# A change to a kernel

A Trainium2 kernel in raw Bass. Each change is traced through the code before it is run; then its result is given, and at the end why.

## The inputs

From the reference program:

~~~python
kernel_name = 'mk_perceiver_d1_seqx_r4_6d8b02'
~~~

The reference program's inputs, by name, type and shape:

~~~text
x: float32 [4, 256, 256]
ctx_768: float32 [4, 4096, 192]
L0_xattn_Wq: float32 [256, 256]
L0_xattn_bq: float32 [256]
L0_xattn_Wk: float32 [192, 256]
L0_xattn_bk: float32 [256]
L0_xattn_Wv: float32 [192, 256]
L0_xattn_bv: float32 [256]
L0_xattn_Wo: float32 [256, 256]
L0_xattn_bo: float32 [256]
L0_attn_Wk: float32 [256, 256]
L0_attn_Wq: float32 [256, 256]
L0_attn_Wv: float32 [256, 256]
L0_attn_Wo: float32 [256, 256]
L0_attn_bo: float32 [256]
L0_attn_kln_g: float32 [16]
L0_attn_kln_b: float32 [16]
L0_attn_qln_g: float32 [16]
L0_attn_qln_b: float32 [16]
L0_ffn_slot_init: float32 [64, 256]
L0_ffn_w1: float32 [512, 128]
L0_ffn_b1: float32 [128]
L0_ffn_w2: float32 [128, 64]
L0_ffn_b2: float32 [64]
L0_ffn_tau: float32 [1]
L0_ffn_Wih: float32 [768, 256]
L0_ffn_Whh: float32 [768, 256]
L0_ffn_bih: float32 [768]
L0_ffn_bhh: float32 [768]
L0_ffn_wq: float32 [256, 64]
L0_ffn_bq: float32 [64]
L0_ffn_wk: float32 [256, 64]
L0_ffn_bk: float32 [64]
L0_ffn_wv: float32 [256, 256]
L0_ffn_bv: float32 [256]
L0_ffn_ln_g: float32 [256]
L0_ffn_ln_b: float32 [256]
L0_ffn_wvp: float32 [256, 256]
L0_ffn_bvp: float32 [256]
L0_ffn_wo: float32 [256, 256]
L0_ffn_bo: float32 [256]
~~~

## The kernel

This version passes the check below. Parts that the changes do not touch are left out, as marked.

~~~python
from contextlib import ExitStack
import concourse.bass as bass
from concourse import mybir
ALU = mybir.AluOpType
ACT = mybir.ActivationFunctionType
F32 = mybir.dt.float32
BF16 = mybir.dt.bfloat16
I32 = mybir.dt.int32
AX = mybir.AxisListType
P = 128
B, T, D = 4, 256, 256
S, C = 4096, 192
H = 16
DH = D // H
VW = DH + 1
NT = B * T // P
QT = T // P
C2 = C - P
# ... lines 19 to 24 stand in the diff
LD = 12
AHEAD = UQ + LD
NP = 11 * UQ + 48 + AHEAD
RB = 12
# ... lines 29 to 35 left out
def build(nc, a, out):
    with ExitStack() as ctx:
# ... lines 38 to 49 left out
        kps = psum("kps")
        banks.close()
        setA, setB = psum("setA", 4), psum("setB", 4)
        x_sb = sb("x_sb", [P, NT, D])
        xn = sb("xn", [P, NT, D])
# ... lines 55 to 60 left out
        prob = sb("prob", [P, 8, 512])
# ... lines 62 to 70 left out
        ctx4 = sb("ctx4", [P, 4, 2, CH])
        wk = sb("wk", [P, 2, D])
        wv = sb("wv", [P, 2, D])
# ... lines 74 to 76 left out
        bk2 = sb("bk2", [P, 2])
# ... lines 78 to 80 left out
        kres = kraw[:, 1536:2560].rearrange("p (n g t) -> p n g t", n=2, g=2)
# ... lines 82 to 85 left out
        def parts_of(c):
            if c >= KLEAD or c % 8 < 2:
                return kparts[:, c % 2, :, :, :]
            return kspare[:, c % 2, :, :, :] if c % 8 < 4 else kprob[:, c % 8 - 4, :, :, :]
# ... lines 90 to 111 left out
        identb = sb("identb", [P, P], BF16)
        shrow = sb("shrow", [P, P], BF16)
        negclip = sb("negclip", [P, 1])
        epsc = sb("epsc", [P, 1])
        onescol = sb("onescol", [P, 1])
# ... lines 117 to 123 stand in the diff
        slotT = wqflat[:, 0:256].rearrange("p (c s) -> p c s", c=2)
        slots = wqflat[:, 256:512]
# ... lines 126 to 134 left out
        bias = {}
        at = 0
        for name, n in (("L0_ffn_b1", FH), ("L0_ffn_bq", QS), ("L0_ffn_bk", QS), ("L0_ffn_bv", D)):
            bias[name] = brow[0:1, at:at + n]
# ... lines 139 to 149 left out
        free_v = v_raw[:, 8704:16896]
        v2e = free_v[:, 0:2048].rearrange("p (t d) -> p t d", t=NT)
# ... lines 152 to 158 stand in the diff
        shT = low_vh[:, 1024:2048]
        sel = cflat[:, 1344:1600].bitcast(BF16).rearrange("p (r k) -> p r k", r=4)
# ... lines 161 to 170 left out
        gate_bias = xn[:, 0:6, :].rearrange("p t d -> p (t d)").rearrange("p (n w) -> p n w", n=2)
# ... lines 172 to 218 left out
        consts, rest_set, bqs_set = sem("consts"), sem("rest_set"), sem("bqs_set")
# ... lines 220 to 223 left out
        rows_set, ones_set, vcol_set = sem("rows_set"), sem("ones_set"), sem("vcol_set")
        ctx_in = [sem(f"ctx_in{n}") for n in range(4)]
        k_ps, k_1, k_r, k_2, k_3 = (sem(f"k_{n}") for n in ("ps", "1", "res", "2", "3"))
# ... lines 227 to 231 left out
        m_row, m_clip, m_1, m_res, m_2, m_3 = (sem(f"m_{n}") for n in ("row", "clip", "1", "res", "2", "3"))
# ... lines 233 to 246 left out
        v2_zero, a_ps, a_max, a_part, sel_set, shT_ps, shT_out, a_exp, p_used, o2_rc, o2_out = (
            sem(f"a_{n}") for n in ("zero", "ps", "max", "part", "sel", "shT_ps", "shT_out", "exp", "p_used",
# ... lines 249 to 267 left out
        def ctx_sem(c):
            for first, n, count in ((16, 0, 0), (12, 1, 64), (8, 0, 64), (4, 3, 32), (2, 2, 32), (1, 1, 32), (0, 0, 32)):
                if c >= first and c < 16:
# ... lines 271 to 277 stand in the diff
            if c < KLEAD:
                return (kscr_w + spare_w)[c % 8], 32 * (c // 8 + 1)
            return kscr_w[c % 2], 32 * (3 + (c - KLEAD) // 2 + 1)
        def fill(m):
# ... lines 282 to 284 left out
        def bank_of_max(n):
            return mxb[n % 2] if n < NP else (mxb[0], mxb[1], kps)[(n - NP) % 3]
        def block_in(n):
            return stacks_in[n % 4], 64 * (n // 4 + 1)
        def k_job(q, k):
            c = KLEAD + 4 * q + k // 2
            return c if k % 2 == 0 and c < NCH else None
        def v_job(q, k):
# ... lines 293 to 302 stand in the diff
                if parted(q, k) is not None:
                    parted_at[q, k] = len(parted_at)
        def parts_ready(q, k):
            return part_step, 7 + 6 * (parted_at[q, k] + 1)
        @block.sync
        def _(sp):
            early = v_raw[:, 0:8704].rearrange("p (c w) -> p c w", w=544)
            def load_early(first, end, n):
                sp.dma_start(early[:, first:end, 0:CH],
                             a["ctxT"][first:end, 0:P, :].rearrange("c p t -> p c t")).then_inc(ctx_in[n], 16)
                sp.dma_start(early[0:C2, first:end, CH:2 * CH],
                             a["ctxT"][first:end, P:C, :].rearrange("c p t -> p c t")).then_inc(ctx_in[n], 16)
# ... lines 315 to 322 left out
            def load_ctx(slot, c):
                sp.dma_start(ctx4[:, slot, 0, :], a["ctxT"][c, 0:P, :]).then_inc(ctx_in[slot], 16)
                sp.dma_start(ctx4[0:C2, slot, 1, :], a["ctxT"][c, P:C, :]).then_inc(ctx_in[slot], 16)
            def load_parted(slot, c):
                sp.dma_start(ctx4[:, slot, 0, :], a["ctxT"][c, 0:P, :]).then_inc(ctx_in[slot], 16)
                for half in (slice(0, C2), slice(C2, P)):
                    sp.dma_start(ctx4[half, slot, 1, :], a["ctxT"][c, P:C, :]).then_inc(ctx_in[slot], 16)
            def write_k(c):
                sp.wait_ge(k_3, c + 1)
                for g in range(2):
                    sp.dma_start(kscr[g * P:(g + 1) * P, :, c * CH:(c + 1) * CH],
                                 parts_of(c)[:, g, :, :]).then_inc(written(c)[0], 16)
# ... lines 335 to 342 left out
            def load_block(n):
                q, k = n // 8, n % 8
                b, r0 = q // 4, 64 * (q % 4)
                for c in (16 * b + 2 * k, 16 * b + 2 * k + 1):
                    sp.wait_ge(*written(c))
                src = kscr[r0:r0 + 64, :, b * S + k * 512:b * S + (k + 1) * 512]
                cols = slice(n % RB * 512, n % RB * 512 + 512)
                done = block_in(n)[0]
# ... lines 351 to 356 left out
            def load_q(q):
                b, r0, to = q // 4, 64 * (q % 4), 4 * (q % 3)
                cols = slice(b * T, (b + 1) * T)
# ... lines 360 to 362 left out
                sp.dma_start(qst[0:48, to:to + 4, :],
                             qscr1[r0:r0 + 64, :, cols].rearrange("(j d) r t -> (d r) j t", j=4)).then_inc(qst_in, 16)
                for n, scr in enumerate((qscr2, qscr2, qscr3)):
                    sp.dma_start(qst[48 + 16 * n:64 + 16 * n, to:to + 4, :],
                                 scr[r0:r0 + 64, cols].rearrange("(j d) t -> d j t", j=4)).then_inc(qst_in, 16)
            sp.dma_start(wk[:, 0, :], a["L0_xattn_Wk"][0:P, :]).then_inc(w_in, 16)
            load_early(0, 1, 0)
            sp.dma_start(wk[0:C2, 1, :], a["L0_xattn_Wk"][P:C, :]).then_inc(w_in, 16)
            sp.dma_start(wk[C2:C2 + 1, 1, :], a["L0_xattn_bk"].rearrange("(o n) -> o n", o=1)).then_inc(w_in, 16)
# ... lines 372 to 387 left out
            for c in range(16, KLEAD):
                slot = late_slot[c]
                sp.wait_ge(ctx_in[slot], ctx_sem(c)[1] - 32)
                load_ctx(slot, c)
# ... lines 392 to 400 left out
            load_q(2)
            for n, name in enumerate(("L0_xattn_bo", "L0_attn_bo", "L0_ffn_bo")):
# ... lines 403 to 413 stand in the diff
                    if 8 * q + k + RB < 8 * NQ:
                        load_block(8 * q + k + RB)
                    if k == 0 and 3 <= q + 2 < NQ:
                        load_q(q + 2)
                    if k % 2 == 1 and k_job(q, k - 1) is not None:
# ... lines 419 to 425 stand in the diff
                        sp.wait_ge(v_ps, c + 1)
                        load_parted(2 + c % 2, c + 2)
# ... lines 428 to 445 left out
                    if q == 12 and k == 2:
                        for c in (NCH - 2, NCH - 1):
                            sp.wait_ge(*written(c))
                        for name, row in bias.items():
                            sp.dma_start(row, a[name].rearrange("(o n) -> o n", o=1)).then_inc(rows_in, 16)
# ... lines 451 to 464 left out
        def _(pool):
# ... lines 466 to 468 left out
            pool.affine_select(out=ident[:, :], in_=ident[:, :], compare_op=ALU.not_equal, fill=1.0, base=0,
                               pattern=[[-1, P]], channel_multiplier=1).then_inc(consts, 1)
            early = v_raw[:, 0:8704].rearrange("p (c w) -> p c w", w=544)
            pool.wait_ge(consts, 3)
            pool.memset(early[C2:C2 + 1, 3:16, CH:2 * CH], 1.0).then_inc(consts, 1)
            pool.wait_ge(consts, 4)
            pool.memset(ctx4[C2:C2 + 1, :, 1, :], 1.0).then_inc(consts, 1)
            pool.wait_ge(consts, 5)
            pool.memset(identb[:, :], 0.0).then_inc(consts, 1)
            pool.memset(negclip[:, :], -CLIP).then_inc(consts, 1)
            pool.wait_ge(consts, 7)
# ... lines 480 to 486 stand in the diff
                                   ALU.subtract).then_inc(k_3, 1)
            def q_split(b):
                cols = slice(b * T, (b + 1) * T)
                pool.wait_ge(q_full, 2 * (b + 1))
                pool.tensor_copy(q1[:, :, cols], q_sb[:, :, cols]).then_inc(q_1, 1)
                pool.wait_ge(q_1, b + 1)
                pool.tensor_tensor(qres[:, :, cols], q_sb[:, :, cols], q1[:, :, cols], ALU.subtract).then_inc(q_r1, 1)
                pool.wait_ge(q_r1, b + 1)
                pool.tensor_copy(q2[:, :, cols], qres[:, :, cols]).then_inc(q_2, 1)
                pool.wait_ge(q_2, b + 1)
                pool.tensor_tensor(q3[:, :, cols], qres[:, :, cols], q2[:, :, cols], ALU.subtract).then_inc(q_3, 1)
            def add_bias(k):
                pool.wait_ge(ln_xn, NT * (k + 1))
                for n in range(4):
                    xs = x_sb[:, 2 * n:2 * n + 2, :]
                    pool.tensor_tensor(xs, xs, bo[:, k, :].unsqueeze(1).to_broadcast([P, 2, D]),
                                       ALU.add).then_inc(x_bias, 1)
# ... lines 504 to 515 left out
            pool.tensor_tensor(w_raw[low_rows, :, :], w_raw[low_rows, :, :], w_p[low_rows, :, 0, :],
                               ALU.subtract).then_inc(part_step, 1)
            pool.wait_ge(part_step, 3)
            pool.tensor_tensor(w_raw[high_rows, :, :], w_raw[high_rows, :, :], w_p[high_rows, :, 1, :],
                               ALU.subtract).then_inc(part_step, 1)
# ... lines 521 to 525 left out
            pool.tensor_tensor(w_p[high_rows, :, 0, :], w_raw[high_rows, :, :], w_mid[high_rows, :, :],
                               ALU.subtract).then_inc(part_step, 1)
            pool.wait_ge(part_step, 7)
            def ctx_split(q, k):
                if k > 7:
                    q, k = q + 1, k - 8
                if q == NQ or parted(q, k) is None:
                    return
                c, m = parted(q, k), k % 2
                raw, to = ctx4[:, 2 * m + c % 2, 1, :], ctx_p[:, m, c % 2, :, :]
                before = 7 + 6 * parted_at[q, k]
                pool.wait_ge(*(v_ctx_sem(c) if m else k_ctx_sem(c)))
                pool.tensor_copy(to[:, 0, :], raw).then_inc(part_step, 1)
                pool.wait_ge(part_step, before + 1)
                pool.tensor_copy(to[low_rows, 1, :], raw[low_rows, :]).then_inc(part_step, 1)
                pool.wait_ge(part_step, before + 2)
                pool.tensor_tensor(raw, raw, to[:, 0, :], ALU.subtract).then_inc(part_step, 1)
                pool.wait_ge(part_step, before + 3)
                pool.tensor_copy(to[high_rows, 1, :], raw[high_rows, :]).then_inc(part_step, 1)
                pool.wait_ge(part_step, before + 4)
                pool.tensor_copy(to[low_rows, 2, :], raw[low_rows, :]).then_inc(part_step, 1)
                pool.wait_ge(part_step, before + 5)
                pool.tensor_tensor(to[high_rows, 2, :], raw[high_rows, :], to[high_rows, 1, :],
# ... lines 549 to 558 stand in the diff
            pool.memset(v4[:, 32:64, :, DH:VW], 1.0).then_inc(vcol_set, 1)
            def clip(n):
# ... lines 561 to 568 left out
                pool.tensor_tensor(p, p, bound, ALU.subtract).then_inc(clip_step, 1)
# ... lines 570 to 572 left out
                pool.tensor_tensor(p, p, bound, ALU.add).then_inc(clip_done, 1)
            for q in range(NQ):
                pool.wait_ge(flag_set, q + 1)
                clipping = pool.value_load(flag[0:1, 0:1])
                with pool.If(clipping != 0):
                    for t in range(UQ):
                        if t % 8 == 0:
                            ctx_split(q, t // 8 + 2)
                        clip(q * UQ + t)
                        if t % 16 == 14 and k_job(q, t // 16 * 2) is not None:
                            k_split(k_job(q, t // 16 * 2))
                with pool.Else():
                    pool.sem_inc(clip_step, 3 * UQ)
                    pool.sem_inc(clip_done, UQ)
                    for k in range(8):
                        ctx_split(q, k + 2)
                        if k % 2 == 0 and k_job(q, k) is not None:
                            k_split(k_job(q, k))
                if q == 0:
                    pool.wait_ge(bo_in, 48)
# ... lines 593 to 599 stand in the diff
                    pool.memset(causal, 0.0).then_inc(rest_set, 1)
                    pool.memset(halfones[:, :, :], 0.0).then_inc(rest_set, 1)
                    pool.memset(apart, 0.0).then_inc(rest_set, 1)
                    pool.wait_ge(rest_set, 6)
                    for n in range(2):
                        pool.memset(apart[n * SL:(n + 1) * SL, (1 - n) * SL:(2 - n) * SL], -1e30).then_inc(rest_set, 1)
                        pool.wait_ge(rest_set, 7 + n)
                    for e in range(2):
                        pool.memset(halfones[:, e, e * DH:(e + 1) * DH], 1.0).then_inc(rest_set, 1)
                    for n, (rep, width, base) in enumerate(((8, DH, 0), (4, 2 * DH, 0), (4, 2 * DH, DH))):
                        pool.affine_select(out=spread[:, n, :].rearrange("d (r c) -> d r c", r=rep),
# ... lines 611 to 621 stand in the diff
                            pool.wait_ge(sel_set, 1 + 3 * j + part)
                            pool.affine_select(out=sel, in_=sel, compare_op=ALU.not_equal, fill=1.0,
                                               base=-(32 * j + part), pattern=[[-3, 4], [0, P]],
                                               channel_multiplier=1).then_inc(sel_set, 1)
# ... lines 626 to 629 left out
            pool.wait_ge(xnT_ps, 8)
            pool.wait_ge(ln_xn, 2 * NT)
# ... lines 632 to 637 stand in the diff
            pool.tensor_tensor(lexp, lexp, lsum[:, :, 1:2].to_broadcast([P, NT, SL]), ALU.mult).then_inc(l_sum, 1)
        @block.scalar
        def _(act):
# ... lines 641 to 644 left out
            act.dma_start(wv[:, 0, :], a["L0_xattn_Wv"][0:P, :]).then_inc(wv_in, 16)
            act.dma_start(wv[0:C2, 1, :], a["L0_xattn_Wv"][P:C, :]).then_inc(wv_in, 16)
            def deviation(first, end):
                act.wait_ge(ln_ag, end)
                act.activation(rstd[:, first:end, 0], mv[:, first:end, 1], ACT.Sqrt, bias=epsc[:, :]).then_inc(ln_sq, 1)
# ... lines 650 to 653 left out
            def queries(b):
                act.wait_ge(bqs_set, 1)
                act.wait_ge(q_ps, b + 1)
                for g in range(2):
                    act.activation(q_sb[:, g, b * T:(b + 1) * T], misc[:, g * T:(g + 1) * T], ACT.Identity,
                                   bias=bqs[:, g:g + 1], scale=DH ** -0.5).then_inc(q_full, 1)
            def k_first(c):
# ... lines 661 to 674 stand in the diff
                    act.wait_ge(qscr_w, 256)
                if c >= 32:
# ... lines 677 to 684 left out
            def low_bound(q, pair):
                act.wait_ge(low_ps, 2 * q + pair + 1)
                wait(act, clip_done, UQ * q)
                act.activation(low[:, 2 * pair:2 * pair + 2, :], misc[:, :].rearrange("p (j t) -> p j t", j=2),
                               ACT.Exp, bias=negclip[:, :]).then_inc(low_set, 1)
# ... lines 690 to 694 left out
            def load_early(first, end, n):
                act.wait_ge(ctx_in[n], 32)
                act.dma_start(early[:, first:end, 0:CH],
                              a["ctxT"][first:end, 0:P, :].rearrange("c p t -> p c t")).then_inc(ctx_in[n], 16)
                act.dma_start(early[0:C2, first:end, CH:2 * CH],
                              a["ctxT"][first:end, P:C, :].rearrange("c p t -> p c t")).then_inc(ctx_in[n], 16)
            def load_first(n):
                act.wait_ge(*written(2 * n))
                act.wait_ge(*written(2 * n + 1))
                src = kscr[0:64, :, n * 512:(n + 1) * 512]
                cols = slice(n * 512, n * 512 + 512)
                done = block_in(n)[0]
                if n >= 4:
                    act.wait_ge(done, 64)
                act.dma_start(kst[0:48, :, cols], src.rearrange("(j d) r t -> (d r) j t", j=4)).then_inc(done, 16)
                for m, r in enumerate((0, 1, 0)):
                    act.dma_start(kst[48 + 16 * m:64 + 16 * m, :, cols],
                                  src[:, r:r + 1, :].rearrange("(j d) r t -> (d r) j t", j=4)).then_inc(done, 16)
# ... lines 713 to 760 left out
            for n in range(NU):
# ... lines 762 to 765 left out
                act.activation(exps(n), st[n % 3][:, :], ACT.Exp).then_inc(exp_done, 1)
                if t == 2:
                    low_bound(q, 0)
                if t == 4 and q > 0:
# ... lines 770 to 778 stand in the diff
                        v_copy(kps, c)
                if t == 60 and q + 1 < NQ:
# ... lines 781 to 783 left out
            def root(k, half):
                act.wait_ge(ln_ag, NT * k + half.stop)
                act.activation(rstd[:, half, 0], mv[:, half, 1], ACT.Sqrt, bias=epsc[:, :]).then_inc(ln_sq, 1)
# ... lines 787 to 801 left out
            def values_out(n):
                act.wait_ge(v2_ps, n + 1)
                act.wait_ge(v2_zero, 2)
# ... lines 805 to 824 left out
            for m in range(4):
                act.wait_ge(kqT_ps, 2 * m + 2)
                for e in range(2):
                    act.activation((qeT, qoT)[e][:, :, m * T:(m + 1) * T],
                                   (acc, kps, st[1], mxb[0])[m][:, :].rearrange("p (g t) -> p g t", g=2), ACT.Identity,
                                   bias=gbp[:, 1 + e, 1:2], scale=gbp[:, 1 + e, 0:1]).then_inc(qT_out, 1)
            act.wait_ge(sel_set, 14)
            def shift_turned(b):
                at = (setB[:, 0:2, 3 * P:4 * P], setA[:, 2:4, 3 * P:4 * P])[b // 3]
                act.wait_ge(a_max, 8 * b + 14) if b < 3 else act.wait_ge(shT_ps, 1)
                act.activation(shT[:, b * T:(b + 1) * T].rearrange("p (n q) -> p n q", n=2), at,
                               ACT.Copy).then_inc(shT_out, 1)
            for b in range(3):
# ... lines 838 to 846 stand in the diff
            root(2, slice(6, NT))
            for n in range(2):
# ... lines 849 to 851 left out
            for n in range(2):
                act.wait_ge(h_ps, n + 1)
                act.activation(hT[:, n * 512:(n + 1) * 512], (mxb[1], acc)[n][:, :], ACT.Gelu,
                               bias=cvec[:, :]).then_inc(h_out, 1)
            act.wait_ge(l_sub, 1)
            act.activation(e8, e8, ACT.Exp).then_inc(l_exp, 1)
            act.wait_ge(l_sub, 2)
            act.activation(lexp, lsub, ACT.Exp).then_inc(l_exp, 1)
# ... lines 860 to 872 left out
            act.activation(att, att, ACT.Exp).then_inc(c_exp, 1)
            act.wait_ge(ln_ag, 3 * NT + 2)
            act.activation(rstd[:, 0:2, 0], mv[:, 0:2, 1], ACT.Sqrt, bias=epsc[:, :]).then_inc(ln_sq, 1)
# ... lines 876 to 879 left out
        def _(dve):
            early = v_raw[:, 0:8704].rearrange("p (c w) -> p c w", w=544)
            dve.memset(early[C2:C2 + 1, 0:3, CH:2 * CH], 1.0).then_inc(rows_set, 1)
            dve.memset(kst[96:99, 0, 0:512], 1.0).then_inc(ones_set, 1)
            dve.memset(shrow[:, :], 0.0).then_inc(rows_set, 1)
# ... lines 885 to 901 stand in the diff
                for j in range(first, end):
                    dve.wait_ge(ln_st, j + 1)
                    dve.bn_aggr(mv[:, j, :], stats[:, j, :]).then_inc(ln_ag, 1)
            def norm_scale(first, end, n):
# ... lines 906 to 908 left out
                for j in range(first, end):
                    dve.tensor_scalar(xn[:, j, :], x_sb[:, j, :], mv[:, j, 0:1], rstd[:, j, 1:2],
                                      ALU.subtract, ALU.mult).then_inc(ln_xn, 1)
# ... lines 912 to 925 left out
            def shift_step(q, t):
# ... lines 927 to 938 left out
                elif t == 55:
                    dve.wait_ge(m_1, q + 1)
                    dve.scalar_tensor_tensor(sres[:, :, :], shift[:, :, :], -1.0, sparts[:, :, :, 0],
                                             ALU.mult, ALU.subtract).then_inc(m_res, 1)
# ... lines 943 to 974 left out
            done = misc[:, 0:T].rearrange("p (n j d) -> p n j d", n=QT, j=4)
# ... lines 976 to 1008 left out
            for m in range(AHEAD):
# ... lines 1010 to 1013 left out
                if m % 2 == 0 and 4 <= m < 16:
                    j = m // 2
                    dve.wait_ge(ln_rc, 2)
                    dve.tensor_scalar(xn[:, j, :], x_sb[:, j, :], mv[:, j, 0:1], rstd[:, j, 1:2],
                                      ALU.subtract, ALU.mult).then_inc(ln_xn, 1)
# ... lines 1019 to 1025 left out
            def add_norm(k, banks):
                def add(n):
# ... lines 1028 to 1030 left out
                    dve.tensor_tensor(xs, xs, banks[n][:, :], ALU.add).then_inc(x_new, 1)
# ... lines 1032 to 1038 left out
            add = add_norm(0, (mxb[0], mxb[1], kps, acc))
            def turned_out(n):
# ... lines 1041 to 1044 left out
                for c in range(2):
                    done = dve.tensor_scalar(xnT[:, c, n * T:(n + 1) * T],
                                             (mxb[0], mxb[1], kps, mxb[1])[n][:, c * T:(c + 1) * T], bv2[:, c:c + 1],
                                             None, ALU.add)
                done.then_inc(xnT_dve, 1)
            def scale(first, end):
                for j in range(first, end):
                    dve.tensor_scalar(xn[:, j, :], x_sb[:, j, :], mv[:, j, 0:1], rstd[:, j, 1:2],
                                      ALU.subtract, ALU.mult).then_inc(ln_xn, 1)
            for n in range(NU):
# ... lines 1055 to 1060 left out
                    dve.tensor_scalar(flag[0:1, :], flagf[0:1, :], NEAR, None, ALU.is_gt).then_inc(flag_set, 1)
                if t == 10 and q > 0:
# ... lines 1063 to 1071 stand in the diff
                elif t == 2:
                    slot_constants()
                elif t == 4:
                    centre_weights()
                elif t == 8:
# ... lines 1077 to 1080 left out
                elif t == 16:
                    dve.wait_ge(rows_in, 16 * (len(bias) + 2))
                    dve.wait_ge(g_pre_ps, 1)
                    dve.tensor_tensor(gpre[0], mxb[1][:, :], gate_bias[:, 0, 0:2 * D], ALU.add).then_inc(g_pre_out, 1)
                    dve.wait_ge(g_pre_out, 1)
                    dve.tensor_tensor(gpre[0], gpre[0], gate_bias[:, 1, 0:2 * D], ALU.add).then_inc(g_pre_out, 1)
                elif t == 18:
                    turned_out(0)
                elif t == 20:
                    dve.wait_ge(g_pre_ps, 2)
                    dve.tensor_copy(gpre[1][:, 0:D], gate_bias[:, 0, 2 * D:3 * D]).then_inc(g_pre_out, 1)
                    dve.tensor_tensor(gpre[1][:, D:2 * D], kps[:, D:2 * D], gate_bias[:, 1, 2 * D:3 * D],
                                      ALU.add).then_inc(g_pre_out, 1)
# ... lines 1094 to 1149 left out
            def a_shift(b):
                tok = slice(2 * b, 2 * b + 2)
# ... lines 1152 to 1178 left out
            add = add_norm(1, (st[2], mxb[0], st[2], mxb[0]))
# ... lines 1180 to 1278 left out
        def _(pe):
            def quarters(to, weights, moving, start, stop):
# ... lines 1281 to 1341 left out
            def project_k(product, bank, chunk, g):
                for n in range(2):
                    rows = P if n == 0 else C2 + 1
                    mm = product(bank[:, g * CH:(g + 1) * CH], wk[0:rows, n, g * P:(g + 1) * P], chunk[0:rows, n, :],
                                 n == 0, n == 1)
                if g == 1:
# ... lines 1348 to 1354 stand in the diff
                    mm.then_inc(v_ps, 1)
            def parted_k(c, g):
                to = kps[:, g * CH:(g + 1) * CH]
# ... lines 1358 to 1365 stand in the diff
                for i in range(3):
                    mm = quarters(to, ctx_p[:, 1, c % 2, i, tok], w_p[:, 1, min(i, 1), :], False, i == 2)
                if t == 1:
                    mm.then_inc(v_ps, 1)
            def early_k(c, g):
                if g == 0:
                    pe.wait_ge(*ctx_sem(c))
                    wait(pe, k_r, c - 1)
                project_k(whole, bank_of_k(c), ctx_of(c), g)
# ... lines 1375 to 1379 left out
            def max_unit(product, n):
# ... lines 1381 to 1383 left out
                if n % 8 == 0:
                    pe.wait_ge(*block_in(n // 8))
# ... lines 1386 to 1392 stand in the diff
            def score_unit(n):
                q, t = n // UQ, n % UQ
# ... lines 1395 to 1398 left out
                for h in range(2):
                    at = (8 * q + s // 2) % RB * 512 + (2 * s + h) % 4 * P
                    mm = quarters(st[n % 3][:, h * T:(h + 1) * T], kst[0:99, j, at:at + P],
# ... lines 1402 to 1424 left out
            def values(q, k):
# ... lines 1426 to 1430 left out
                if k == 0:
                    wait(pe, acc_out, q)
                    if q == 0:
                        pe.wait_ge(k_r, KLEAD)
                for n in range(2 * k, 2 * k + 2):
                    for j in range(4):
                        h = 4 * (q % 4) + j
                        mm = pe.matmul(acc[32 * j:32 * j + VW, 0:T], v4[:, q // 4 % 2 * 32 + n, h, :],
                                       exps(UQ * q + 4 * (n // 2) + j)[:, n % 2 * T:(n % 2 + 1) * T],
                                       start=(n == 0), stop=(n == 31), skip_group_check=True)
                mm.then_inc(pv_done, 1)
            def finish(q):
# ... lines 1443 to 1445 left out
                for qt in range(QT):
                    mm = quarters(misc[:, qt * P:(qt + 1) * P], accs[:, qt * P:(qt + 1) * P], ident[:, :], True, True)
                mm.then_inc(fin_ps, 1)
            def slot_products(t):
                whh = wt["ffn_WhhT"]
# ... lines 1451 to 1457 stand in the diff
                    for c in range(2):
                        pe.matmul(mxb[0][:, 8:9], wt["L0_ffn_w1"][:, 2 + c, :], smean[:, 1, c:c + 1], start=(c == 0),
                                  stop=False)
                    pe.matmul(mxb[0][:, 8:9], bias["L0_ffn_b1"], ones[0:1, 0:1], start=False, stop=True)
# ... lines 1462 to 1465 left out
                elif t in (8, 12):
# ... lines 1467 to 1481 left out
            pe.wait_ge(rows_set, 4)
# ... lines 1483 to 1491 left out
            for c in range(2, 6):
                for g in range(2):
# ... lines 1494 to 1499 stand in the diff
                max_unit(whole, n)
                f = fill(n)
                if f is None:
                    pass
                elif f < 30:
# ... lines 1505 to 1508 left out
                elif f < 42 and f % 4 == 2:
                    turn_early((f - 30) // 4 + 1)
                elif f < 42 and f % 4 == 1:
# ... lines 1512 to 1524 left out
            pe.wait_ge(v_out, VLEAD)
            pe.wait_ge(xnT_act, 2)
            pe.wait_ge(xnT_dve, 2)
            for n in range(NU):
# ... lines 1529 to 1531 left out
                if n + AHEAD < NU:
                    max_unit(quarters, n + AHEAD)
# ... lines 1534 to 1541 left out
                if t % 8 in (0, 4):
                    g = t % 8 // 4
                    c = k_job(q, k)
# ... lines 1545 to 1565 stand in the diff
                if t == 62 and q + 1 < NQ:
                    turn_shift(q + 1, 1)
                if q == NQ - 1:
# ... lines 1569 to 1571 left out
            def keep_busy(n, bank):
                for _ in range(n):
                    pe.matmul(bank[:, :], identb[:, :], shT[:, 0:512], start=True, stop=True)
            four = (mxb[1], acc, misc, kps)
# ... lines 1576 to 1620 left out
            def a_scores(n):
# ... lines 1622 to 1624 left out
                tok = b * T
# ... lines 1626 to 1630 left out
                for qt in range(QT):
                    for j in range(4):
                        row = slice(32 * j, 32 * j + 32)
                        pe.matmul(bank[:, j, qt * P:(2 * qt + 1) * P], q[row, g, tok + qt * P:tok + (qt + 1) * P],
                                  kT[row, g, tok:tok + (qt + 1) * P], start=(qt == 0), stop=False,
                                  skip_group_check=True)
                if n in (6, 10, 14):
# ... lines 1638 to 1644 stand in the diff
                for qt in range(QT):
                    tr = pe.matmul(bank[:, qt, 3 * P:4 * P], aparts[:, 2 * b + qt, :], identb[:, :],
                                   start=(b == 3), stop=True, skip_group_check=True)
                if b == 3:
                    tr.then_inc(shT_ps, 1)
            def a_shifted(n):
                b, r = n // 4, n % 4
                g, e = r // 2, r % 2
                tok = b * T
                q = (qeT, qoT)[e]
                pe.wait_ge(shT_out, 4 if b == 3 else 3)
                if n > 0:
                    pe.wait_ge(a_exp, n)
                for kt in range(QT):
                    cols = slice(kt * T, kt * T + T - kt * P)
                    for j in range(4):
                        row = slice(32 * j, 32 * j + 32)
                        pe.matmul(setB[:, j, cols], kT[row, g, tok + kt * P:tok + (kt + 1) * P],
                                  q[row, g, tok + kt * P:tok + T], start=(kt == 0), stop=False, skip_group_check=True)
                for kt in range(QT):
# ... lines 1665 to 1681 stand in the diff
                    for kt in range(QT):
                        for j in range(4):
                            h = 8 * g + 2 * j
# ... lines 1685 to 1691 stand in the diff
            pe.wait_ge(kT_out, 2)
            pe.wait_ge(qT_out, 4)
# ... lines 1694 to 1702 left out
            def own_out(b):
                pe.wait_ge(o2_out, 2 * b + 2)
                if b >= 2:
                    pe.wait_ge(x_new, 4 + b - 1)
                for j in range(2):
                    t = 2 * b + j
                    for c in range(2):
# ... lines 1710 to 1721 stand in the diff
            keep_busy(3, acc)
            for half in range(2):
# ... lines 1724 to 1795 left out
            for r in range(2):
                pe.matmul(mxb[0][:, r * P:(r + 1) * P], identb[:, :], apart, start=(r == 0), stop=False,
                          skip_group_check=True)
# ... lines 1799 to 1808 left out
            for r in range(2):
                pe.matmul(kps[:, r * D:(r + 1) * D], ones[0:1, 0:P], bias["L0_ffn_bv"], start=(r == 0), stop=False,
                          skip_group_check=True)
# ... lines 1812 to 1818 left out
            for r in range(2):
                mm = pe.matmul(kps[:, r * D:(r + 1) * D], attT[:, r, :], vs4[:, r, :], start=False, stop=True,
                               skip_group_check=True)
# ... lines 1822 to 1874 left out
~~~

## The check

Each version is built for the chip and then run in the instruction-level simulator with its race detector on. The run must end, and the outputs must be finite and agree with the reference within bounds. A version can fail by a data race, a semaphore race, a deadlock, NaN or inf, wrong values, a read of memory that it has not written, or a refusal by the build. The simulator fills memory that was never written with NaN and refuses most reads of bytes that still belong to an earlier tile.

## Change 1, to the kernel above

~~~diff
--- before.py
+++ after.py
@@ -19,6 +19,7 @@
 CH = 256
 NCH = B * S // CH
 KLEAD, VLEAD = 20, 17
+KPART, VPART = 22, 19
 NQ = B * H // 4
 UQ = 64
 NU = NQ * UQ
@@ -117,7 +118,7 @@
         cflat = ctx4[:, :, :, :].rearrange("p a n t -> p (a n t)")
         ones = cflat[0:1, 0:512]
         spread = cflat[0:DH, 512:896].rearrange("p (n q) -> p n q", n=3)
-        causal = cflat[:, 896:1280].bitcast(BF16).rearrange("p (m n q) -> p m n q", m=2, n=3)
+        causal = cflat[:, 896:1088].bitcast(BF16).rearrange("p (n q) -> p n q", n=3)
         apart = cflat[:, 1280:1344].bitcast(BF16)
         brow = kraw[0:1, 0:2368]
         wqflat = wq[:, :, :].rearrange("p c n -> p (c n)")
@@ -152,7 +153,9 @@
         v2o = o_sb[:, :, :, :].rearrange("p b q d -> p (b q) d")
         kqc = free_v[:, 2048:6144].rearrange("p (t h d) -> p t h d", t=NT, d=DH)
         ffn_v = free_v[:, 6144:8192]
-        pexp = prob[:, :, :].rearrange("p n q -> p (n q)")[:, 0:3072].rearrange("p (n j q) -> p n j q", n=2, j=4)
+        pexp2 = prob[:, :, :].rearrange("p n q -> p (n q)")[:, 0:3072].rearrange("p (n j q) -> p n j q", n=2, j=4)
+        pexp = (pexp2[:, 0, :, :], pexp2[:, 1, :, :],
+                xn[:, 0:6, :].rearrange("p t d -> p (t d)").rearrange("p (j q) -> p j q", j=4))
         free_k = kst[:, :, :].rearrange("p a s -> p (a s)").bitcast(F32)
         low_vh = free_k[:, 8192:9472].bitcast(BF16)
         aparts = low_vh[:, 0:1024].rearrange("p (t c) -> p t c", t=NT)
@@ -271,7 +274,7 @@
                     return ctx_in[n], count
             return ctx_in[late_slot[c]], (96, 96, 64, 64)[late_slot[c]]
         def k_ctx_sem(c):
-            return ctx_in[c % 2], 96 + 48 * ((c - KLEAD) // 2 + 1)
+            return ctx_in[c % 2], 96 + 32 + 48 * ((c - KLEAD) // 2)
         def v_ctx_sem(c):
             return ctx_in[2 + c % 2], 64 + 48 * ((c - 19) // 2 + 1 if c % 2 else (c - 18) // 2)
         def written(c):
@@ -293,10 +296,10 @@
             c = VLEAD + 4 * q + k // 2
             return c if k % 2 == 1 and c < NCH else None
         def parted(q, k):
-            if k % 2 == 0:
-                return k_job(q, k)
-            c = v_job(q, k)
-            return c if c is not None and c >= VLEAD + 2 else None
+            c = v_job(q, k) if k % 2 else k_job(q, k)
+            return c if c is not None and c >= (VPART if k % 2 else KPART) else None
+        def k_steps(c):
+            return c if c <= KPART else 2 * c - KPART
         parted_at = {}
         for q in range(NQ):
             for k in range(8):
@@ -403,11 +406,11 @@
                 sp.dma_start(bo[:, n, :], a[name].rearrange("(o n) -> o n", o=1).to_broadcast([P, D])).then_inc(bo_in, 16)
             sp.wait_ge(v_ps, VLEAD)
             sp.wait_ge(k_ps, 17)
-            load_parted(0, KLEAD)
+            load_ctx(0, KLEAD)
             for c in range(16, KLEAD):
                 write_k(c)
             sp.wait_ge(k_ps, KLEAD)
-            load_parted(1, KLEAD + 1)
+            load_ctx(1, KLEAD + 1)
             for q in range(NQ):
                 for k in range(8):
                     sp.wait_ge(st_ps, UQ * q + 8 * k + 8)
@@ -419,7 +422,7 @@
                         write_k(k_job(q, k - 1))
                     c = k_job(q, k)
                     if c is not None and c + 2 < NCH:
-                        sp.wait_ge(k_ps, c + 1)
+                        sp.wait_ge(k_ps, k_steps(c + 1))
                         load_parted(c % 2, c + 2)
                     c = v_job(q, k)
                     if c is not None and c + 2 < NCH:
@@ -480,7 +483,7 @@
             pool.affine_select(out=identb[:, :], in_=identb[:, :], compare_op=ALU.not_equal, fill=1.0, base=0,
                                pattern=[[-1, P]], channel_multiplier=1).then_inc(consts, 1)
             def k_split(c):
-                pool.wait_ge(k_r, c + 1)
+                pool.wait_ge(k_r, k_steps(c + 1))
                 pool.tensor_copy(parts_of(c)[:, :, 1, :], kres[:, c % 2, :, :]).then_inc(k_2, 1)
                 pool.wait_ge(k_2, c + 1)
                 pool.tensor_tensor(parts_of(c)[:, :, 2, :], kres[:, c % 2, :, :], parts_of(c)[:, :, 1, :],
@@ -549,10 +552,7 @@
                                    ALU.subtract).then_inc(part_step, 1)
                 pool.wait_ge(part_step, before + 6)
             for c in range(16, KLEAD):
-                if c == 18:
-                    ctx_split(0, 0)
                 k_split(c)
-            ctx_split(0, 1)
             pool.wait_ge(v_ps, VLEAD)
             pool.memset(v4[:, 0:32, :, DH:VW], 1.0).then_inc(vcol_set, 1)
             pool.wait_ge(qscr_w, 256)
@@ -593,7 +593,7 @@
                     add_bias(0)
                 if q == 12:
                     pool.wait_ge(v_ps, NCH)
-                    pool.wait_ge(k_ps, NCH)
+                    pool.wait_ge(k_ps, k_steps(NCH))
                     pool.memset(ones, 1.0).then_inc(rest_set, 1)
                     pool.memset(onescol[:, :], 1.0).then_inc(rest_set, 1)
                     pool.memset(spread, 0.0).then_inc(rest_set, 1)
@@ -611,11 +611,9 @@
                                            in_=spread[:, n, :].rearrange("d (r c) -> d r c", r=rep),
                                            compare_op=ALU.not_equal, fill=1.0, base=base, pattern=[[0, rep], [-1, width]],
                                            channel_multiplier=1).then_inc(rest_set, 1)
-                    for m, sign in enumerate((1, -1)):
-                        for n in (0, 2):
-                            pool.affine_select(out=causal[:, m, n, :], in_=causal[:, m, n, :], compare_op=ALU.is_ge,
-                                               fill=-1e30, base=0, pattern=[[-sign, P]],
-                                               channel_multiplier=sign).then_inc(rest_set, 1)
+                    for n in (0, 2):
+                        pool.affine_select(out=causal[:, n, :], in_=causal[:, n, :], compare_op=ALU.is_ge, fill=-1e30,
+                                           base=0, pattern=[[-1, P]], channel_multiplier=1).then_inc(rest_set, 1)
                     pool.memset(sel, 0.0).then_inc(sel_set, 1)
                     for j in range(4):
                         for part in range(3):
@@ -632,6 +630,12 @@
             pool.memset(v2e, 0.0).then_inc(v2_zero, 1)
             pool.memset(v2o, 0.0).then_inc(v2_zero, 1)
             add_bias(1)
+            for n in range(16):
+                pool.wait_ge(a_exp, n + 1)
+                for m in (0, 2):
+                    later = pexp[n % 3][:, :, m * P:(m + 1) * P]
+                    pool.affine_select(out=later, in_=later, compare_op=ALU.is_ge, fill=0.0, base=0,
+                                       pattern=[[0, 4], [1, P]], channel_multiplier=-1).then_inc(v2_zero, 1)
             add_bias(2)
             pool.wait_ge(l_sum, 2)
             pool.wait_ge(l_exp, 2)
@@ -661,14 +665,14 @@
                 act.wait_ge(k_ps, c + 1)
                 if c >= 8:
                     act.wait_ge(*written(c - 8 if c < KLEAD else c - 4 if c < KLEAD + 2 else c - 2))
-                if c >= KLEAD:
-                    for g in range(2):
-                        done = act.activation(parts_of(c)[:, g, 0, :], kps[:, g * CH:(g + 1) * CH], ACT.Identity,
-                                              bias=bk2[:, g:g + 1])
-                    done.then_inc(k_1, 1)
-                    return
                 act.activation(parts_of(c)[:, :, 0, :], bank_of_k(c)[:, :].rearrange("p (g t) -> p g t", g=2),
                                ACT.Copy).then_inc(k_1, 1)
+            def k_first_half(c, g):
+                act.wait_ge(k_ps, k_steps(c) + g + 1)
+                if g == 0:
+                    act.wait_ge(*written(c - 2))
+                act.activation(parts_of(c)[:, g, 0, :], kps[:, g * CH:(g + 1) * CH], ACT.Identity,
+                               bias=bk2[:, g:g + 1]).then_inc(k_1, 1)
             def v_copy(bank, c):
                 act.wait_ge(v_ps, c + 1)
                 if c == 18:
@@ -770,9 +774,13 @@
                     save_acc(q - 1)
                 if t == 6:
                     low_bound(q, 1)
+                if t % 8 in (1, 5):
+                    c = k_job(q, t // 8)
+                    if c is not None and c >= KPART:
+                        k_first_half(c, t % 8 // 4)
                 if t % 8 == 5:
                     c = k_job(q, t // 8)
-                    if c is not None:
+                    if c is not None and c < KPART:
                         k_first(c)
                     c = v_job(q, t // 8)
                     if c is not None:
@@ -838,9 +846,9 @@
                 shift_turned(b)
             for n in range(16):
                 act.wait_ge(a_ps, 16 + n + 1)
-                if n >= 2:
-                    act.wait_ge(p_used, n - 1)
-                act.activation(pexp[:, n % 2, :, :], setB[:, :, 0:3 * P], ACT.Exp).then_inc(a_exp, 1)
+                if n >= 3:
+                    act.wait_ge(p_used, n - 2)
+                act.activation(pexp[n % 3], setB[:, :, 0:3 * P], ACT.Exp).then_inc(a_exp, 1)
                 if n == 0:
                     shift_turned(3)
             root(2, slice(0, 6))
@@ -885,17 +893,18 @@
             dve.memset(spad[:, :, :, :], 0.0).then_inc(rows_set, 1)
             dve.wait_ge(rows_set, 3)
             dve.memset(shrow[96:99, :], 1.0).then_inc(rows_set, 1)
+            dve.memset(wv[C2:C2 + 1, 1, :], 0.0).then_inc(rows_set, 1)
             def k_rest(c):
                 dve.wait_ge(k_1, c + 1)
                 wait(dve, k_3, c - 1)
-                if c >= KLEAD:
-                    for g in range(2):
-                        done = dve.scalar_tensor_tensor(kres[:, c % 2, g, :], kps[:, g * CH:(g + 1) * CH], bk2[:, g:g + 1],
-                                                        parts_of(c)[:, g, 0, :], ALU.add, ALU.subtract)
-                    done.then_inc(k_r, 1)
-                    return
                 dve.tensor_tensor(kres[:, c % 2, :, :], bank_of_k(c)[:, :].rearrange("p (g t) -> p g t", g=2),
                                   parts_of(c)[:, :, 0, :], ALU.subtract).then_inc(k_r, 1)
+            def k_rest_half(c, g):
+                dve.wait_ge(k_1, k_steps(c) + g + 1)
+                if g == 0:
+                    dve.wait_ge(k_3, c - 1)
+                dve.scalar_tensor_tensor(kres[:, c % 2, g, :], kps[:, g * CH:(g + 1) * CH], bk2[:, g:g + 1],
+                                         parts_of(c)[:, g, 0, :], ALU.add, ALU.subtract).then_inc(k_r, 1)
             def norm_part(first, end):
                 for j in range(first, end):
                     dve.bn_stats(stats[:, j, :], x_sb[:, j, :]).then_inc(ln_st, 1)
@@ -1063,9 +1072,13 @@
                     take_sums(q - 1)
                 if t == 12 and q > 0:
                     normalise(q - 1)
+                if t % 8 in (2, 6):
+                    c = k_job(q, t // 8)
+                    if c is not None and c >= KPART:
+                        k_rest_half(c, t % 8 // 4)
                 if t % 8 == 6:
                     c = k_job(q, t // 8)
-                    if c is not None:
+                    if c is not None and c < KPART:
                         k_rest(c)
                 if q + 1 < NQ:
                     shift_step(q + 1, t)
@@ -1348,7 +1361,7 @@
                     mm.then_inc(k_ps, 1)
             def project_v(product, bank, chunk, t):
                 for n in range(2):
-                    rows = P if n == 0 else C2
+                    rows = P if n == 0 else C2 + 1
                     mm = product(bank[:, t * D:(t + 1) * D], chunk[0:rows, n, t * P:(t + 1) * P], wv[0:rows, n, :],
                                  n == 0, n == 1)
                 if t == 1:
@@ -1358,8 +1371,7 @@
                 quarters(to, wk[:, 0, g * P:(g + 1) * P], ctx4[:, c % 2, 0, :], True, False)
                 for i in range(3):
                     mm = quarters(to, w_p[:, 0, min(i, 1), g * P:(g + 1) * P], ctx_p[:, 0, c % 2, i, :], False, i == 2)
-                if g == 1:
-                    mm.then_inc(k_ps, 1)
+                mm.then_inc(k_ps, 1)
             def parted_v(c, t):
                 to, tok = kps[:, t * D:(t + 1) * D], slice(t * P, (t + 1) * P)
                 quarters(to, ctx4[:, 2 + c % 2, 0, tok], wv[:, 0, :], True, False)
@@ -1386,7 +1398,7 @@
                 wait(pe, max_red, n - 1 if n < NP + 2 else n - 2)
                 if n == NP + 2:
                     pe.wait_ge(v_out, NCH)
-                    pe.wait_ge(k_r, NCH)
+                    pe.wait_ge(k_r, k_steps(NCH))
                 j, qt, at = m % 8 // 2, m % 2, n // 8 % RB * 512
                 product(bank_of_max(n)[:, :], qst[0:96, 4 * (q % 3) + j, qt * P:(qt + 1) * P],
                         kst[0:96, j, at:at + 512], True, True).then_inc(max_ps, 1)
@@ -1451,7 +1463,7 @@
                 if t == 4:
                     pe.wait_ge(late_in, 16 * len(wt))
                     pe.wait_ge(rows_in, 16 * len(bias))
-                    pe.wait_ge(rest_set, 17)
+                    pe.wait_ge(rest_set, 15)
                     pe.wait_ge(small_in, 16 * 13)
                     pe.wait_ge(sm_out, 2)
                     pe.wait_ge(max_red, NU)
@@ -1494,6 +1506,7 @@
                     early_k(c, g)
                 if c == 3:
                     pe.wait_ge(wv_in, 16 * 2)
+                    pe.wait_ge(rows_set, 5)
                 for g in range(2 if c > 2 else 0):
                     early_v(c - 3, g)
             for n in range(AHEAD):
@@ -1545,21 +1558,31 @@
                     if c is not None:
                         if g == 0:
                             pe.wait_ge(*k_ctx_sem(c))
-                            pe.wait_ge(*parts_ready(q, k))
-                            pe.wait_ge(k_r, c)
+                            pe.wait_ge(k_r, k_steps(c))
                             pe.wait_ge(v_out, VLEAD + 4 * q + k // 2)
-                        parted_k(c, g)
+                        if c < KPART:
+                            project_k(quarters, kps, ctx4[:, c % 2, :, :], g)
+                        else:
+                            if g == 0:
+                                pe.wait_ge(*parts_ready(q, k))
+                            else:
+                                pe.wait_ge(k_r, k_steps(c) + 1)
+                            parted_k(c, g)
                     c = v_job(q, k)
                     if c is not None:
                         if g == 0:
                             pe.wait_ge(*v_ctx_sem(c))
-                            if parted(q, k) is not None:
-                                pe.wait_ge(*parts_ready(q, k))
-                            pe.wait_ge(k_r, min(KLEAD + 4 * q + k // 2 + 1, NCH))
                             pe.wait_ge(v_out, c)
-                        if parted(q, k) is None:
+                        before = KLEAD + 4 * q + k // 2
+                        if before >= NCH:
+                            pe.wait_ge(k_r, k_steps(NCH))
+                        else:
+                            pe.wait_ge(k_r, k_steps(before + 1))
+                        if c < VPART:
                             project_v(quarters, kps, ctx4[:, 2 + c % 2, :, :], g)
                         else:
+                            if g == 0:
+                                pe.wait_ge(*parts_ready(q, k))
                             parted_v(c, g)
                 if t == 59 and q + 1 < NQ:
                     turn_shift(q + 1, 0)
@@ -1638,7 +1661,7 @@
                     a_turn(b - 1, bank[:, 0:2, :])
                 for j in range(4):
                     mm = pe.matmul(bank[:, j, 0:3 * P].rearrange("p (n q) -> p n q", q=P)[:, 0:3:2, :], identb[:, :],
-                                   causal[:, 0, 0:3:2, :], start=False, stop=True, skip_group_check=True)
+                                   causal[:, 0:3:2, :], start=False, stop=True, skip_group_check=True)
                 mm.then_inc(a_ps, 1)
             def a_turn(b, bank):
                 pe.wait_ge(a_part, 4 * b + 4)
@@ -1665,17 +1688,14 @@
                     cols = slice(kt * T, kt * T + T - kt * P)
                     for j in range(4):
                         row = slice(32 * j, 32 * j + 32)
-                        pe.matmul(setB[:, j, cols], sel[row, r, :], shT[row, tok + kt * P:tok + T],
-                                  start=False, stop=False, skip_group_check=True)
-                for j in range(4):
-                    mm = pe.matmul(setB[:, j, 0:3 * P].rearrange("p (n q) -> p n q", q=P)[:, 0:3:2, :], identb[:, :],
-                                   causal[:, 1, 0:3:2, :], start=False, stop=True, skip_group_check=True)
+                        mm = pe.matmul(setB[:, j, cols], sel[row, r, :], shT[row, tok + kt * P:tok + T],
+                                       start=False, stop=True, skip_group_check=True)
                 mm.then_inc(a_ps, 1)
             def a_values(n):
                 b, r = n // 4, n % 4
                 g, e = r // 2, r % 2
                 u = n // 2
-                pe.wait_ge(a_exp, n + 1)
+                pe.wait_ge(v2_zero, 2 + 2 * n + 2)
                 if e == 0 and u >= 2:
                     pe.wait_ge(o2_out, u - 1)
                 for which in range(2):
@@ -1685,7 +1705,7 @@
                             seen = (v2e, v2o)[e][:, 2 * b + kt, h * DH:(h + 2) * DH]
                             mm = pe.matmul(setA[32 * j:32 * j + 32, u % 2, which * T + kt * P:(which + 1) * T],
                                            halfones[:, e, :] if which else seen,
-                                           pexp[:, n % 2, j, kt * T:kt * T + T - kt * P],
+                                           pexp[n % 3][:, j, kt * T:kt * T + T - kt * P],
                                            start=(which == 0 and e == 0 and kt == 0), stop=(e == 1 and kt == 1),
                                            skip_group_check=True)
                 mm.then_inc(p_used, 1)
@@ -1710,12 +1730,13 @@
                         mm = pe.matmul((st[2], mxb[0])[b % 2][:, j * D:(j + 1) * D], xnT[:, c, t * P:(t + 1) * P],
                                        wt["attn_WoT"][:, c, :], start=(c == 0), stop=(c == 1))
                 mm.then_inc(out_ps, 1)
-            for n in range(16):
+            for n in range(17):
                 if n + 1 < 16:
                     a_shifted(n + 1)
-                a_values(n)
-                if n in (5, 9, 13):
-                    own_out(n // 4 - 1)
+                if n > 0:
+                    a_values(n - 1)
+                if n - 1 in (5, 9, 13):
+                    own_out((n - 1) // 4 - 1)
             pe.wait_ge(a_exp, 16)
             keep_busy(6, acc)
             own_out(3)
~~~

### Trace

1. Inventory, in diff order.
- `KPART, VPART = 22, 19` are new constants.
- `causal` shrinks to columns 896:1088.
- `pexp` becomes three buffers, the third over `xn[:, 0:6, :]`.
- `k_ctx_sem`, `parted`, `k_steps`: K chunks 20 and 21 become unparted, and `k_ps`/`k_r`/`k_1` count two per chunk from 22 on.
- SP: chunks 20 and 21 use `load_ctx`, and the `k_ps` wait is rescaled.
- Pool: `k_split` wait rescaled; two `ctx_split` calls removed; `k_ps` wait rescaled; `causal` selects go from four to two; 32 selects over `pexp` are added, counted by `v2_zero`.
- ACT: `k_first_half`; `p_used` wait is now n - 2.
- DVE: `wv` row 64 memset, `k_rest_half`.
- PE: V products use 65 rows; `parted_k` increments per half; new waits; `rest_set` 15; no causal product in `a_shifted`; `a_values` runs one step later.

2. Counts. `k_steps(22)` = 22, `k_steps(23)` = 24, `k_steps(64)` = 106. `k_ps` gains one per chunk up to 21, giving 22, then two each: chunk 22 gives 24 and chunk 63 gives 106. `k_1` and `k_r` follow the same pattern. The old-style waits left in print (`k_r, KLEAD`, `k_ps, 17`, `k_ps, KLEAD`) lie at or below 22, where both counts agree.

3. Context loads. Slot 0 stands at 96; `load_ctx(0, 20)` gives 128, and `k_ctx_sem(20)` = 128. `load_parted(0, 22)` adds 48, giving 176 = 128 + 48. Chunk 21 gives 128 and chunk 23 gives 176 on slot 1. For chunk 62 the formula gives 128 + 48·21, matching 21 parted loads. The load of c+2 waits `k_steps(c + 1)`: 21 for c = 20, and 24 for c = 22, after both halves. That also protects `ctx_p[:, 0, c % 2]`.

4. Do chunks 20 and 21 see the bias? `project_k` takes 65 rows; `wk[64, 1]` holds `bk`, and context row 64 was set to 1.0 by `pool.memset(ctx4[C2:C2 + 1, :, 1, :], 1.0)`. `load_ctx` writes rows 0:64 only, and the first load to overwrite row 64 is chunk 22, after chunk 20's products. ACT then uses a plain Copy, so the bias enters once. `bank_of_k` is left out, so its value for 20 and 21 cannot be read.

5. Parts order. `k_job(0, 4)` = 22, `v_job(0, 5)` = 19, `k_job(0, 6)` = 23. `parted_at[0, 4]` = 0. Pool reaches `ctx_split(0, 4)` at k = 2, the first real split; (0,0) and (0,1) are None, so removing those calls loses nothing. `before` = 7 and `parts_ready` = 13 agree.

6. K halves in one bank, `kps`. PE writes g = 0 at t%8 = 0. ACT reads at 1 after `k_steps(c) + 1`, and DVE at 2 after `k_1`. PE's g = 1 waits `k_r, k_steps(c) + 1`, so neither reader overlaps the second write; its start flag clears bits of a half already finished and read. The following V job waits `k_steps(before + 1)`: for c = 19 (q=0, k=5), `before` = 22 and the wait is 24. At q = 11, `before` = 64 takes the 106 branch. The next K job waits `v_out`: at (0,6) that is 20, meaning chunk 19 was copied.

7. Can the half waits form a cycle? PE unit 4 needs DVE unit 2, which needs ACT unit 1, which needs PE unit 0. `max_unit(4 + AHEAD)` itself needs the reduction of index 2 + AHEAD, so PE already depends on DVE about that far along. `written(c - 2)` concerns a job 32 units back, stored by SP at the next odd k. `k_3 >= c - 1` is met by Pool's split 32 units back, also on the clipping path (t = 14 for a job starting at 0). No cycle is visible.

8. `parts_of(c)` and `kres[c % 2]`: ACT waits `written(c - 2)` and DVE waits `k_3, c - 1` at g = 0; g = 1 follows on each in-order queue. Pool reads after `k_steps(c + 1)`.

9. V row 64. `wv[64, 1]` is written 0.0 as the fifth `rows_set` increment, and PE waits 5 before the first `early_v`. The context row is 1.0 and already read by K. The product adds 0. The `wv` DMA covers rows 0:64, disjoint from this one.

10. `rest_set`: six memsets, two `apart`, two `halfones`, three `spread`, two `causal` = 15, as PE waits. `causal` holds 192 words = 384 bf16 = 3·128.

11. Mask by selection. `pexp` columns 0:128 and 256:384 are the diagonal blocks (keys on partitions). The predicate is q - k >= 0 with fill 0, which keeps the causal part. Patterns `[[0, 4], [1, P]]` match the [128, 4, 128] view. The operand is in SBUF, legal for Pool. The fill replaces the value rather than multiplying it. The sums through `halfones` read the masked values as well.

12. Handshake. `v2_zero` begins at 2; after n it is 2n + 4, the value `a_values(n)` waits for. `exp(n)` needs `p_used` n - 2, so for n = 3 `a_values(0)` must be done; it was issued in iteration 1. `a_shifted(n + 1)` in iteration n needs `exp(n)`, which needs `a_values(n - 3)` from iteration n - 2. The last trip, n = 16, runs `a_values(15)`. Pool sits in this loop until `a_exp` 16, and `add_bias(1)` came before it. No deadlock.

13. `a_shifted` now ends with row-tiled products. Tile j goes to bank j, so different row tiles never share a bank. The Trainium skill's TensorE page says matmuls finish in program order and one increment on the last is sound, so `a_ps` covers all four banks.

14. The new alias on `xn[:, 0:6]`. First write: `exp(2)` waits `a_ps` 19, posted by PE after its transposes of `xn`. The `gate_bias` reads precede the LayerNorm that rewrote `xn`. Last read: `a_values(14)`, as 14 % 3 = 2. Could the next LayerNorm overwrite it first? `root(2, slice(0, 6))` follows `exp(15)`, which assures only `p_used` 13, so ACT does not order it. DVE must drain outputs 14 and 15 (`o2_out` 8, as `own_out(3)` needs); if that precedes the scaling of tiles 0 to 5 in its queue, `p_used` 16 orders the write. Those DVE lines are left out, so this stays open.

15. Weighing. Every printed count agrees, and no printed line yields a fault. The riskiest access is `pexp[2]` over `xn`: its first write is closed by `act.wait_ge(a_ps, 16 + n + 1)`, while its end rests on unprinted DVE order. If there is a failure, a data race there is the likeliest. The forecast is a pass.

Verdict before the run: it passes the check (chance of passing: 75 in 100).

### Result

The version passed the check. It also gave the right result on a Trainium2 chip.

## Why change 1 passed

A near version failed with a data race:

~~~text
PsumBankConflict: PSUM bank conflict (core 0): PE WRITE(kps) and the earlier Activation READ(kps) both use PSUM bank 7, partitions 0-31, and nothing orders them: the earlier instruction is Activation instruction #136 and engine PE is only synchronized with Activation instructions through #135.
Prior Instruction I-14190 : ACT Activation wait:S[k_written0]>=128 out=[dt.bfloat16@kraw_set:[[5120, 128], [1, 256]]] in=[dt.float32@kps_set:[[512, 128], [1, 256]], dt.float32@bk2_set:[[2, 128], [1, 1]], 1, 0] func=ActivationFunctionType.Identity  update:S[k_1]++1
[cut]
~~~

From that version to this one:

~~~diff
--- before.py
+++ after.py
@@ -1566,4 +1566,6 @@
                             if g == 0:
                                 pe.wait_ge(*parts_ready(q, k))
+                            else:
+                                pe.wait_ge(k_r, k_steps(c) + 1)
                             parted_k(c, g)
                     c = v_job(q, k)
@@ -1575,6 +1577,4 @@
                         if before >= NCH:
                             pe.wait_ge(k_r, k_steps(NCH))
-                        elif g == 0 and before >= KPART:
-                            pe.wait_ge(k_r, k_steps(before) + 1)
                         else:
                             pe.wait_ge(k_r, k_steps(before + 1))
~~~

The easiest place to break is `kps`, now filled and read in two halves of the same bank. For chunk 22, `parted_k` writes columns 0:256 at t%8 = 0. `k_first_half` and `k_rest_half` then read them, and PE returns to the bank at t%8 = 4.

The halves' columns are disjoint. But the Trainium skill's PSUM page says two engines on one bank and quadrant collide even at disjoint columns, so the bank needs ordering.

The near version lacked `pe.wait_ge(k_r, k_steps(c) + 1)` under `else`. Its message names an ACT read of 256 columns of `kps` that waits `k_written0` at 128. `written(20)` gives 32 * 4 = 128, so this is `k_first_half(22, 0)`. The unordered PE write is likely `parted_k(22, 1)`.

With the wait, PE holds for `k_r` = 23. DVE posts it after `dve.wait_ge(k_1, k_steps(c) + g + 1)`, so both readers of the first half are done.

The second hunk covers the following V job. Before it, g = 0 waited only 23 for `before` = 22, leaving the readers of the second half unordered. It now waits `k_steps(23)` = 24. No run shows that gap alone (not run); the message does not name it. The bank rule comes from the message and the skill page.

The trace in hindsight. Step 6 decided it: it quotes `k_r, k_steps(c) + 1` for the second half and recounts 24 for the V job after chunk 22, exactly the two waits in which the near version differs. The step 15 ranking put the `xn` alias first, while the shown failure was in `kps`.

Recounted: `k_steps(64)` = 106, slot 0 at 176 for chunk 22, `rest_set` 15, `v2_zero` 2n + 4.

Step 4 left `bank_of_k` open, and step 14 left open the DVE order that ends the use of `pexp[2]`. Step 14's account of the earlier `xn` readers also rests partly on left-out lines. The pass shows no race there in the simulator; the correct chip result is one observation, not proof of that order.

To carry over. When a PSUM result is split into halves so that other engines read one half early, check that each later TensorE write to that bank, the other half and the next job included, waits for every reader of the bank, since disjoint columns do not prevent a conflict.
